# A change to a kernel

A Trainium2 kernel in Tile. Each change is traced through the code before it is run; then its result is given, and at the end why.

## The inputs

From the reference program:

~~~python
kernel_name = 'mk_seq_postln_d1_jaxref_r4_6ea376'
~~~

The reference program's inputs, by name, type and shape:

~~~text
L0_attn_x: float32 [1, 4096, 256]
L0_attn_Wqkv_w: float32 [256, 256]
L0_attn_Wqkv_b: float32 [256]
L0_attn_U: float32 [16, 32]
L0_attn_Wo_w: float32 [256, 256]
L0_ffn_w1_w: float32 [1024, 256]
L0_ffn_w1_s: float32 [1024]
L0_ffn_w2_w: float32 [1024, 256]
L0_ffn_w2_s: float32 [1024]
L0_ffn_h1_w: float32 [1024, 1024]
L0_ffn_h1_s: float32 [1024]
L0_ffn_h2_w: float32 [1024, 1024]
L0_ffn_h2_s: float32 [1024]
L0_ffn_w3_w: float32 [256, 1024]
L0_ffn_w3_s: float32 [256]
~~~

## The kernel

This version passes the check below.

~~~python
from contextlib import ExitStack
import concourse.bass as bass
import concourse.tile as tile
from concourse import mybir
from concourse.bass import ts
from concourse.masks import make_identity
from concourse._compat import with_exitstack
F32 = mybir.dt.float32
BF16 = mybir.dt.bfloat16
AF = mybir.ActivationFunctionType
ALU = mybir.AluOpType
AX = mybir.AxisListType
PSUM = bass.MemoryType.PSUM
P = 128
N = 4096
D = 256
H = 16
DK = D // H
HALF = DK // 2
NT = N // P
NG = 4
QB = 512
NQB = N // QB
NKT = N // P
DH = 1024
NC = DH // P
BT = 4
VROW = H * (DK + 1) + 16
ROUND = 12582912.0
LN_EPS = 1e-5
@with_exitstack
def attn_ffn_kernel(
    ctx: ExitStack,
    tc: tile.TileContext,
    x: bass.AP,
    wqkvT: bass.AP,
    bqkv: bass.AP,
    uT: bass.AP,
    woT: bass.AP,
    w1T: bass.AP,
    s1: bass.AP,
    w2T: bass.AP,
    s2: bass.AP,
    h1T: bass.AP,
    hs1: bass.AP,
    h2T: bass.AP,
    hs2: bass.AP,
    w3T: bass.AP,
    s3: bass.AP,
    cos: bass.AP,
    sin: bass.AP,
    blockmask: bass.AP,
    out: bass.AP,
):
    nc = tc.nc
    x_t = x.rearrange("(t p) d -> p t d", p=P)
    out_t = out.rearrange("(t p) d -> p t d", p=P)
    const = ctx.enter_context(tc.tile_pool(name="const", bufs=1))
    stat = ctx.enter_context(tc.tile_pool(name="stat", bufs=4))
    ident = const.tile([P, P], F32, name="ident")
    make_identity(nc, ident)
    identb = const.tile([P, P], BF16, name="identb")
    make_identity(nc, identb)
    ones = const.tile([P, P], F32, name="ones")
    nc.gpsimd.memset(ones, 1.0)
    eps = const.tile([P, 1], F32, name="eps")
    nc.gpsimd.memset(eps, LN_EPS)
    y_all = const.tile([P, NT, D], F32, name="y_all")
    sgn_qkv = const.tile([P, 2, D], BF16, name="sgn_qkv")
    alpha_qkv = const.tile([P, D], F32, name="alpha_qkv")
    sgn_o = const.tile([P, 2, D], BF16, name="sgn_o")
    alpha_o = const.tile([P, D], F32, name="alpha_o")
    bias_bc = const.tile([P, D], F32, name="bias_bc")
    s3_bc = const.tile([P, D], F32, name="s3_bc")
    nc.gpsimd.dma_start(out=bias_bc, in_=bqkv.partition_broadcast(P))
    nc.gpsimd.dma_start(out=s3_bc, in_=s3.partition_broadcast(P))
    scales = {}
    for name, src in (("s1", s1), ("s2", s2), ("hs1", hs1), ("hs2", hs2)):
        scales[name] = const.tile([P, NC], F32, name=f"sc_{name}")
        nc.gpsimd.dma_start(out=scales[name], in_=src)
    w1_sb = const.tile([P, 2, DH], F32, name="w1_sb")
    w2_sb = const.tile([P, 2, DH], F32, name="w2_sb")
    w3_sb = const.tile([P, NC, D], F32, name="w3_sb")
    def ternary(pool, psum, wT, sgn, alpha):
        w = pool.tile([P, 2, D], F32, name="tw")
        nc.sync.dma_start(out=w, in_=wT.rearrange("(k p) o -> p k o", p=P))
        wabs = pool.tile([P, 2, D], F32, name="tabs")
        nc.scalar.activation(wabs, w, AF.Abs)
        ps = psum.tile([P, 512], F32, name="ps_mm")
        for k in range(2):
            nc.tensor.matmul(
                ps[:, :D], lhsT=ones, rhs=wabs[:, k, :], start=(k == 0), stop=(k == 1)
            )
        nc.vector.tensor_scalar(alpha, ps[:, :D], 1.0 / D, None, ALU.mult)
        tot = pool.tile([P, 1], F32, name="ttot")
        nc.vector.tensor_reduce(tot, ps[:, :D], AX.X, ALU.add)
        th = pool.tile([P, 1], F32, name="tth")
        nc.vector.tensor_scalar(th, tot, 1.0 / (D * D), 0.05, ALU.mult, ALU.mult)
        nth = pool.tile([P, 1], F32, name="tnth")
        nc.vector.tensor_scalar(nth, th, -1.0, None, ALU.mult)
        neg = pool.tile([P, 2, D], F32, name="tneg")
        nc.vector.tensor_scalar(neg, w, nth, None, ALU.is_le)
        nc.vector.scalar_tensor_tensor(sgn, w, th, neg, ALU.is_ge, ALU.subtract)
    def quantize(quantp, src):
        ma = stat.tile([P, BT], F32, name="ma")
        nc.vector.tensor_reduce(ma, src, AX.X, ALU.max, apply_absolute_value=True)
        nc.vector.tensor_scalar(ma, ma, 1e-6, None, ALU.max)
        ma7 = stat.tile([P, BT], F32, name="ma7")
        nc.vector.tensor_scalar(ma7, ma, 1.0 / 7.0, None, ALU.mult)
        rec = stat.tile([P, BT], F32, name="rec")
        nc.vector.reciprocal(rec, ma)
        t = quantp.tile([P, BT, D], F32, name="qtmp")
        nc.vector.tensor_tensor(t, src, rec.unsqueeze(2).broadcast_to([P, BT, D]), ALU.mult)
        nc.vector.tensor_scalar(t, t, 7.0, ROUND, ALU.mult, ALU.add)
        nc.vector.tensor_scalar(t, t, ROUND, -8.0, ALU.subtract, ALU.max)
        q = quantp.tile([P, BT, D], BF16, name="qint")
        nc.vector.tensor_scalar(q, t, 7.0, None, ALU.min)
        return q, ma7
    def quant_linear(quantp, src, sgn, psum_t, psum, evacuate):
        q, ma7 = quantize(quantp, src)
        pt = psum_t.tile([P, 2, BT, P], BF16, name="ps_t")
        for k in range(2):
            for i in range(BT):
                nc.tensor.transpose(pt[:, k, i, :], q[:, i, ts(k, P)], identb)
        qT = quantp.tile([P, 2, BT, P], BF16, name="qT")
        nc.scalar.copy(qT, pt)
        for i0 in range(0, BT, 2):
            ps = psum.tile([P, 512], F32, name="ps_mm")
            for i in range(i0, i0 + 2):
                for k in range(2):
                    nc.tensor.matmul(
                        ps[:, ts(i - i0, D)],
                        lhsT=qT[:, k, i, :],
                        rhs=sgn[:, k, :],
                        start=(k == 0),
                        stop=(k == 1),
                    )
            for i in range(i0, i0 + 2):
                evacuate(i, ps[:, ts(i - i0, D)], ma7[:, i : i + 1])
    with ExitStack() as actx:
        big = actx.enter_context(tc.tile_pool(name="big", bufs=1))
        kpool = actx.enter_context(tc.tile_pool(name="kpool", bufs=2))
        rot = actx.enter_context(tc.tile_pool(name="rot", bufs=1))
        v_all = big.tile([P, NT, VROW], F32, name="v_all")
        v_chunk = v_all[:, :, : H * (DK + 1)].rearrange("p t (c e) -> p t c e", e=DK + 1)
        nc.gpsimd.memset(v_chunk[:, :, :, DK : DK + 1], 1.0)
        nc.gpsimd.memset(v_all[:, :, H * (DK + 1) :], 0.0)
        cos_q = big.tile([P, NT, HALF], F32, name="cos_q")
        sin_q = big.tile([P, NT, HALF], F32, name="sin_q")
        cos_k = big.tile([P, 2, H, HALF], F32, name="cos_k")
        sin_k = big.tile([P, 2, H, HALF], F32, name="sin_k")
        for src, tq, tk in ((cos, cos_q, cos_k), (sin, sin_q, sin_k)):
            nc.gpsimd.dma_start(out=tq, in_=src.rearrange("(t p) f -> p t f", p=P))
            nc.gpsimd.dma_start(out=tk, in_=src.rearrange("(a p c) f -> p a c f", a=2, p=P))
        gmat = big.tile([64, NG, 32], F32, name="gmat")
        k_nat = [big.tile([P, H, NG, 32], F32, name=f"k_nat{a}") for a in range(2)]
        m_aug = [big.tile([P, BT, NG, 32], F32, name=f"m_aug{i}") for i in range(2)]
        for a in range(2):
            nc.vector.memset(k_nat[a], 0.0)
            nc.gpsimd.memset(m_aug[a], 0.0)
            nc.vector.memset(k_nat[a][:, :, :, DK : DK + 1], -1.0)
        with ExitStack() as pctx:
            xin = pctx.enter_context(tc.tile_pool(name="xin", bufs=2))
            quantp = pctx.enter_context(tc.tile_pool(name="quantA", bufs=2))
            prep = pctx.enter_context(tc.tile_pool(name="prep", bufs=1))
            psum_t = pctx.enter_context(tc.tile_pool(name="psA_t", bufs=2, space=PSUM))
            psum = pctx.enter_context(tc.tile_pool(name="psA", bufs=4, space=PSUM))
            ternary(prep, psum, wqkvT, sgn_qkv, alpha_qkv)
            ternary(prep, psum, woT, sgn_o, alpha_o)
            ut = prep.tile([32, DK], F32, name="ut")
            nc.sync.dma_start(out=ut, in_=uT)
            mask = prep.tile([64, NG * 32], F32, name="mask")
            nc.sync.dma_start(out=mask, in_=blockmask)
            ut4 = prep.tile([32, NG, DK], F32, name="ut4")
            nc.gpsimd.tensor_copy(ut4, ut.unsqueeze(1).broadcast_to([32, NG, DK]))
            utp = prep.tile([32, NG, 32], F32, name="utp")
            nc.gpsimd.memset(utp, 0.0)
            nc.gpsimd.tensor_copy(
                utp[:, :, :DK], ut.unsqueeze(1).broadcast_to([32, NG, DK])
            )
            psg = psum.tile([P, 512], F32, name="ps_mm")
            nc.tensor.matmul(
                psg[:64, :P],
                lhsT=ut4.rearrange("r j e -> r (j e)"),
                rhs=utp.rearrange("r j e -> r (j e)"),
                start=True,
                stop=True,
            )
            nc.vector.tensor_tensor(
                gmat.rearrange("p j e -> p (j e)"), psg[:64, :P], mask, ALU.mult
            )
            for b in range(NT // BT):
                xb = xin.tile([P, BT, D], F32, name="xb")
                nc.sync.dma_start(out=xb, in_=x_t[:, ts(b, BT), :])
                def evacuate(i, ps, ma7, b=b):
                    nc.vector.scalar_tensor_tensor(
                        v_chunk[:, b * BT + i, :, :DK],
                        ps.rearrange("p (c e) -> p c e", e=DK),
                        ma7,
                        alpha_qkv.rearrange("p (c e) -> p c e", e=DK),
                        ALU.mult,
                        ALU.mult,
                    )
                    nc.gpsimd.tensor_tensor(
                        v_chunk[:, b * BT + i, :, :DK],
                        v_chunk[:, b * BT + i, :, :DK],
                        bias_bc.rearrange("p (c e) -> p c e", e=DK),
                        ALU.add,
                    )
                quant_linear(quantp, xb, sgn_qkv, psum_t, psum, evacuate)
        nc.sync.dma_start(out=w1_sb, in_=w1T.rearrange("(k p) o -> p k o", p=P))
        nc.sync.dma_start(out=w2_sb, in_=w2T.rearrange("(k p) o -> p k o", p=P))
        nc.sync.dma_start(out=w3_sb, in_=w3T.rearrange("(k p) o -> p k o", p=P))
        qpool = actx.enter_context(tc.tile_pool(name="qpool", bufs=3))
        ppool = actx.enter_context(tc.tile_pool(name="ppool", bufs=4))
        ps_sc = actx.enter_context(tc.tile_pool(name="ps_sc", bufs=2, space=PSUM))
        ps_av = actx.enter_context(tc.tile_pool(name="ps_av", bufs=1, space=PSUM))
        ps_1 = actx.enter_context(tc.tile_pool(name="ps_1", bufs=3, space=PSUM))
        def rotate(eng, lo, hi, even, odd, c, s, shape, key):
            t = [rot.tile(shape, F32, name=f"{key}{i}") for i in range(4)]
            eng.tensor_tensor(t[0], even, c, ALU.mult)
            eng.tensor_tensor(t[1], odd, s, ALU.mult)
            eng.tensor_tensor(lo, t[0], t[1], ALU.subtract)
            eng.tensor_tensor(t[2], even, s, ALU.mult)
            eng.tensor_tensor(t[3], odd, c, ALU.mult)
            eng.tensor_tensor(hi, t[2], t[3], ALU.add)
        def key_steps(g, kT):
            def rotate_keys(a):
                for j in range(NG):
                    src = v_chunk[:, 2 * (NG * g + j) + a]
                    rotate(
                        nc.gpsimd,
                        k_nat[a][:, :, j, :HALF],
                        k_nat[a][:, :, j, HALF:DK],
                        src[:, :, 0:DK:2],
                        src[:, :, 1:DK:2],
                        cos_k[:, a],
                        sin_k[:, a],
                        [P, H, HALF],
                        "rk",
                    )
            def transpose_keys(a, c0):
                ps = ps_1.tile([P, 512], F32, name="ps1")
                for i in range(4):
                    nc.tensor.transpose(
                        ps[:, ts(i, P)],
                        k_nat[a][:, c0 + i].rearrange("p j e -> p (j e)"),
                        ident,
                    )
                nc.vector.tensor_copy(kT[:, (a * H + c0) * P : (a * H + c0 + 4) * P], ps)
            steps = []
            for a in range(2):
                steps.append(lambda a=a: rotate_keys(a))
                for c0 in range(0, H, 4):
                    steps.append(lambda a=a, c0=c0: transpose_keys(a, c0))
            return steps
        def queries(g, qb):
            qn = rot.tile([P, BT, NG, DK], F32, name="qn")
            src = v_chunk[:, ts(qb, BT), ts(g, NG), :]
            c = cos_q[:, ts(qb, BT)].unsqueeze(2).broadcast_to([P, BT, NG, HALF])
            s = sin_q[:, ts(qb, BT)].unsqueeze(2).broadcast_to([P, BT, NG, HALF])
            rotate(
                nc.gpsimd,
                qn[:, :, :, :HALF],
                qn[:, :, :, HALF:],
                src[:, :, :, 0:DK:2],
                src[:, :, :, 1:DK:2],
                c,
                s,
                [P, BT, NG, HALF],
                "rq",
            )
            ps = ps_1.tile([P, 512], F32, name="ps1")
            for i in range(BT):
                nc.tensor.transpose(
                    ps[:64, ts(i, P)], qn[:, i].rearrange("p j e -> p (j e)"), ident
                )
            qr = rot.tile([64, QB], F32, name="qr")
            nc.vector.tensor_copy(qr, ps[:64, :])
            ps2 = ps_1.tile([P, 512], F32, name="ps1")
            nc.tensor.matmul(
                ps2, lhsT=gmat.rearrange("p j e -> p (j e)"), rhs=qr, start=True, stop=True
            )
            qT = qpool.tile([P, QB], F32, name="qT_s")
            nc.vector.tensor_copy(qT, ps2)
            return qT
        def max_steps(qT, kT, aug):
            qa = qpool.tile([P, QB], F32, name="qa")
            state = {}
            def step(i):
                qt, ck = divmod(i, NKT // 4)
                if ck == 0:
                    state["mx"] = stat.tile([P, NG, NKT // 4], F32, name="mx")
                mx = state["mx"]
                for j in range(NG):
                    ps = ps_1.tile([P, 512], F32, name="ps1")
                    nc.tensor.matmul(
                        ps,
                        lhsT=qT[32 * j : 32 * j + 32, ts(qt, P)],
                        rhs=kT[32 * j : 32 * j + 32, ts(ck, 512)],
                        start=True,
                        stop=True,
                    )
                    nc.vector.tensor_reduce(mx[:, j, ck : ck + 1], ps, AX.X, ALU.max)
                if ck == NKT // 4 - 1:
                    nc.vector.tensor_reduce(aug[:, qt, :, DK : DK + 1], mx, AX.X, ALU.max)
                if i == NKT - 1:
                    ps = ps_1.tile([P, 512], F32, name="ps1")
                    for k in range(BT):
                        nc.tensor.transpose(
                            ps[:, ts(k, P)], aug[:, k].rearrange("p j e -> p (j e)"), ident
                        )
                    nc.vector.tensor_tensor(qa, qT, ps, ALU.add)
            return qa, [lambda i=i: step(i) for i in range(NKT)]
        def attend(g, qb, qa, kT, others):
            av = ps_av.tile([P, QB], F32, name="av")
            def weigh(kt, probs):
                a, c = divmod(kt, H)
                for j in range(NG):
                    nc.tensor.matmul(
                        av[32 * j : 32 * j + 32, :],
                        lhsT=v_all[
                            :,
                            2 * (NG * g + j) + a,
                            c * (DK + 1) : c * (DK + 1) + 32,
                        ],
                        rhs=probs[j // 2][:, j % 2, :],
                        start=(kt == 0),
                        stop=(kt == NKT - 1),
                    )
            last = None
            for kt in range(NKT):
                probs = []
                for pair in range(2):
                    sc = ps_sc.tile([P, 2, QB], F32, name="sc")
                    for jj in range(2):
                        r = 32 * (2 * pair + jj)
                        nc.tensor.matmul(
                            sc[:, jj, :],
                            lhsT=kT[r : r + 32, ts(kt, P)],
                            rhs=qa[r : r + 32, :],
                            start=True,
                            stop=True,
                        )
                    pr = ppool.tile([P, 2, QB], F32, name="pr")
                    nc.scalar.activation(pr, sc, AF.Exp)
                    probs.append(pr)
                for f in others.get(kt, ()):
                    f()
                if last is not None:
                    weigh(kt - 1, last)
                last = probs
            weigh(NKT - 1, last)
            ya = qpool.tile([P, QB], F32, name="ya")
            nc.vector.tensor_copy(ya, av)
            ps = ps_1.tile([P, BT, NG, 32], F32, name="ps1")
            for i in range(BT):
                nc.tensor.transpose(
                    ps[:, i].rearrange("p j e -> p (j e)"), ya[:, ts(i, P)], ident
                )
            den = stat.tile([P, BT, NG], F32, name="den")
            nc.vector.reciprocal(den, ps[:, :, :, DK])
            nc.vector.tensor_tensor(
                y_all[:, ts(qb, BT), g * 64 : (g + 1) * 64].rearrange(
                    "p t (j e) -> p t j e", e=DK
                ),
                ps[:, :, :, :DK],
                den.unsqueeze(3).broadcast_to([P, BT, NG, DK]),
                ALU.mult,
            )
        blocks = [(g, qb) for g in range(NG) for qb in range(NQB)]
        kTs = {0: kpool.tile([P, N], F32, name="kT")}
        for f in key_steps(0, kTs[0]):
            f()
        qTs = {0: queries(*blocks[0])}
        qa, steps = max_steps(qTs[0], kTs[0], m_aug[0])
        for f in steps:
            f()
        qTs[1] = queries(*blocks[1])
        for n, (g, qb) in enumerate(blocks):
            others = {}
            next_qa = None
            if n + 1 < len(blocks):
                next_qa, steps = max_steps(
                    qTs.pop(n + 1), kTs[blocks[n + 1][0]], m_aug[(n + 1) % 2]
                )
                for i, f in enumerate(steps):
                    others.setdefault(i, []).append(f)
            if n + 2 < len(blocks):
                def make(n=n):
                    qTs[n + 2] = queries(*blocks[n + 2])
                others[NKT // 2].append(make)
            if qb == NQB - 3 and g + 1 < NG:
                kTs[g + 1] = kpool.tile([P, N], F32, name="kT")
                for i, f in enumerate(key_steps(g + 1, kTs[g + 1])):
                    others[2 * i].append(f)
            attend(g, qb, qa, kTs[g], others)
            qa = next_qa
    with ExitStack() as fctx:
        wpool = fctx.enter_context(tc.tile_pool(name="wpool", bufs=1))
        xpool = fctx.enter_context(tc.tile_pool(name="xpool", bufs=3))
        quantp = fctx.enter_context(tc.tile_pool(name="quantC", bufs=2))
        hpool = fctx.enter_context(tc.tile_pool(name="hpool", bufs=2))
        tmp = fctx.enter_context(tc.tile_pool(name="tmp", bufs=2))
        psum_t = fctx.enter_context(tc.tile_pool(name="psC_t", bufs=2, space=PSUM))
        psum = fctx.enter_context(tc.tile_pool(name="psC", bufs=6, space=PSUM))
        h1_sb = wpool.tile([P, NC, DH], F32, name="h1_sb")
        h2_sb = wpool.tile([P, NC, DH], F32, name="h2_sb")
        def load_x(b):
            xb = xpool.tile([P, BT, D], F32, name="xs")
            nc.sync.dma_start(out=xb, in_=x_t[:, ts(b, BT), :])
            return xb
        xs = {b: load_x(b) for b in range(2)}
        for sb, src in ((h1_sb, h1T), (h2_sb, h2T)):
            for k in range(0, NC, 2):
                nc.sync.dma_start(
                    out=sb[:, k : k + 2, :],
                    in_=src[k * P : (k + 2) * P, :].rearrange("(k p) o -> p k o", p=P),
                )
        def layernorm(t):
            mv = stat.tile([P, BT, 2], F32, name="mv")
            for i in range(BT):
                st = stat.tile([P, 6], F32, name="st")
                nc.vector.bn_stats(st, t[:, i, :])
                nc.vector.bn_aggr(mv[:, i, :], st)
            sd = stat.tile([P, BT], F32, name="sd")
            nc.scalar.activation(sd, mv[:, :, 1], AF.Sqrt, bias=eps)
            rs = stat.tile([P, BT], F32, name="rs")
            nc.vector.reciprocal(rs, sd)
            for i in range(BT):
                nc.vector.tensor_scalar(
                    t[:, i, :],
                    t[:, i, :],
                    mv[:, i, 0:1],
                    rs[:, i : i + 1],
                    ALU.subtract,
                    ALU.mult,
                )
        def front(b):
            xb = xs[b]
            def evacuate(i, ps, ma7):
                o = tmp.tile([P, D], F32, name="o")
                nc.vector.scalar_tensor_tensor(o, ps, ma7, alpha_o, ALU.mult, ALU.mult)
                nc.gpsimd.tensor_tensor(xb[:, i, :], xb[:, i, :], o, ALU.add)
            quant_linear(quantp, y_all[:, ts(b, BT), :], sgn_o, psum_t, psum, evacuate)
            layernorm(xb)
            xT = tmp.tile([P, 2, BT * P], F32, name="xT")
            for k in range(2):
                ps = psum.tile([P, 512], F32, name="ps_mm")
                for i in range(BT):
                    nc.tensor.transpose(ps[:, ts(i, P)], xb[:, i, ts(k, P)], ident)
                nc.vector.tensor_copy(xT[:, k, :], ps)
            return xT
        def product(w, o, src, nk):
            ps = psum.tile([P, 512], F32, name="ps_mm")
            for k in range(nk):
                nc.tensor.matmul(
                    ps,
                    lhsT=w[:, k, ts(o, P)],
                    rhs=src[:, k, :],
                    start=(k == 0),
                    stop=(k == nk - 1),
                )
            return ps
        xT = front(0)
        for b in range(NT // BT):
            ha = hpool.tile([P, NC, BT * P], F32, name="h")
            for o in range(NC):
                pa = product(w1_sb, o, xT, 2)
                pb = product(w2_sb, o, xT, 2)
                gate = tmp.tile([P, BT * P], F32, name="gate")
                nc.scalar.activation(gate, pa, AF.Silu, scale=scales["s1"][:, o : o + 1])
                nc.vector.scalar_tensor_tensor(
                    ha[:, o, :], pb, scales["s2"][:, o : o + 1], gate, ALU.mult, ALU.mult
                )
            if b + 2 < NT // BT:
                xs[b + 2] = load_x(b + 2)
            if b + 1 < NT // BT:
                xT = front(b + 1)
            for w, s in ((h1_sb, "hs1"), (h2_sb, "hs2")):
                hb = hpool.tile([P, NC, BT * P], F32, name="h")
                for o in range(NC):
                    ps = product(w, o, ha, NC)
                    nc.scalar.activation(
                        hb[:, o, :], ps, AF.Gelu, scale=scales[s][:, o : o + 1]
                    )
                ha = hb
            xb = xs.pop(b)
            for i0 in range(0, BT, 2):
                ps = psum.tile([P, 512], F32, name="ps_mm")
                for i in range(2):
                    for k in range(NC):
                        nc.tensor.matmul(
                            ps[:, ts(i, D)],
                            lhsT=ha[:, k, ts(i0 + i, P)],
                            rhs=w3_sb[:, k, :],
                            start=(k == 0),
                            stop=(k == NC - 1),
                        )
                f = tmp.tile([P, 2, D], F32, name="f")
                nc.vector.tensor_tensor(
                    f,
                    ps.rearrange("p (i d) -> p i d", d=D),
                    s3_bc.unsqueeze(1).broadcast_to([P, 2, D]),
                    ALU.mult,
                )
                nc.gpsimd.tensor_tensor(
                    xb[:, i0 : i0 + 2, :], xb[:, i0 : i0 + 2, :], f, ALU.add
                )
            layernorm(xb)
            nc.sync.dma_start(out=out_t[:, ts(b, BT), :], in_=xb)
def kernel(**inputs):
    import numpy as np
    import concourse.bacc as bacc
    from concourse.bass_utils import run_bass_kernel_spmd
    a = {k.removeprefix("L0_"): np.asarray(v) for k, v in inputs.items()}
    inv = (1.0 / np.float32(10000.0) ** (np.arange(HALF, dtype=np.float32) / np.float32(HALF)))
    ang = np.arange(N, dtype=np.float32)[:, None] * inv.astype(np.float32)
    head_of_row = np.arange(64) // DK
    head_of_col = np.arange(P) // 32
    same = head_of_row[:, None] == head_of_col[None, :]
    def per_partition(s):
        return s.reshape(NC, P).T
    arrays = {
        "x": a["attn_x"].reshape(N, D),
        "wqkvT": a["attn_Wqkv_w"].T,
        "bqkv": a["attn_Wqkv_b"].reshape(1, D),
        "uT": a["attn_U"].T,
        "woT": a["attn_Wo_w"].T,
        "w1T": a["ffn_w1_w"].T,
        "s1": per_partition(a["ffn_w1_s"]),
        "w2T": a["ffn_w2_w"].T,
        "s2": per_partition(a["ffn_w2_s"]),
        "h1T": a["ffn_h1_w"].T,
        "hs1": per_partition(a["ffn_h1_s"]),
        "h2T": a["ffn_h2_w"].T,
        "hs2": per_partition(a["ffn_h2_s"]),
        "w3T": a["ffn_w3_w"].T,
        "s3": a["ffn_w3_s"].reshape(1, D),
        "cos": np.cos(ang.astype(np.float64)).astype(np.float32),
        "sin": np.sin(ang.astype(np.float64)).astype(np.float32),
        "blockmask": np.where(same, np.float32(DK**-0.5), np.float32(0.0)),
    }
    nc = bacc.Bacc("TRN2", target_bir_lowering=False, num_devices=1)
    in_map, args = {}, []
    for name, v in arrays.items():
        v = np.ascontiguousarray(v)
        in_map[f"in_{name}"] = v
        args.append(
            nc.dram_tensor(f"in_{name}", v.shape, mybir.dt.from_np(v.dtype), kind="ExternalInput").ap()
        )
    o = nc.dram_tensor("out_0", (N, D), F32, kind="ExternalOutput").ap()
    with tile.TileContext(nc) as tc:
        attn_ffn_kernel(tc, *args, o)
    r = run_bass_kernel_spmd(nc, [in_map], core_ids=[0])
    return r.results[0]["out_0"].reshape(1, N, D)
~~~

## The check

Each version is built for the chip and then run in the instruction-level simulator with its race detector on. The run must end, and the outputs must be finite and agree with the reference within bounds. A version can fail by a data race, a semaphore race, a deadlock, NaN or inf, wrong values, a read of memory that it has not written, or a refusal by the build. The simulator fills memory that was never written with NaN and refuses most reads of bytes that still belong to an earlier tile. Tile gives a tile its slot at its first write; tiles of one tag take their slots in the order in which the code first writes them, while other ready work may be reordered; a deadlock over slots is found when the kernel is built.

## Change 1, to the kernel above

~~~diff
--- before.py
+++ after.py
@@ -80,7 +80,6 @@
         nc.gpsimd.dma_start(out=scales[name], in_=src)
     w1_sb = const.tile([P, 2, DH], F32, name="w1_sb")
     w2_sb = const.tile([P, 2, DH], F32, name="w2_sb")
-    w3_sb = const.tile([P, NC, D], F32, name="w3_sb")
     def ternary(pool, psum, wT, sgn, alpha):
         w = pool.tile([P, 2, D], F32, name="tw")
         nc.sync.dma_start(out=w, in_=wT.rearrange("(k p) o -> p k o", p=P))
@@ -139,7 +138,6 @@
                 evacuate(i, ps[:, ts(i - i0, D)], ma7[:, i : i + 1])
     with ExitStack() as actx:
         big = actx.enter_context(tc.tile_pool(name="big", bufs=1))
-        kpool = actx.enter_context(tc.tile_pool(name="kpool", bufs=2))
         rot = actx.enter_context(tc.tile_pool(name="rot", bufs=1))
         v_all = big.tile([P, NT, VROW], F32, name="v_all")
         v_chunk = v_all[:, :, : H * (DK + 1)].rearrange("p t (c e) -> p t c e", e=DK + 1)
@@ -155,6 +153,9 @@
         gmat = big.tile([64, NG, 32], F32, name="gmat")
         k_nat = [big.tile([P, H, NG, 32], F32, name=f"k_nat{a}") for a in range(2)]
         m_aug = [big.tile([P, BT, NG, 32], F32, name=f"m_aug{i}") for i in range(2)]
+        q_head = [big.tile([P, NG, QB], F32, name=f"q_head{i}") for i in range(3)]
+        for i in range(3):
+            nc.gpsimd.memset(q_head[i], 0.0)
         for a in range(2):
             nc.vector.memset(k_nat[a], 0.0)
             nc.gpsimd.memset(m_aug[a], 0.0)
@@ -210,8 +211,8 @@
                 quant_linear(quantp, xb, sgn_qkv, psum_t, psum, evacuate)
         nc.sync.dma_start(out=w1_sb, in_=w1T.rearrange("(k p) o -> p k o", p=P))
         nc.sync.dma_start(out=w2_sb, in_=w2T.rearrange("(k p) o -> p k o", p=P))
-        nc.sync.dma_start(out=w3_sb, in_=w3T.rearrange("(k p) o -> p k o", p=P))
-        qpool = actx.enter_context(tc.tile_pool(name="qpool", bufs=3))
+        kpool = actx.enter_context(tc.tile_pool(name="kpool", bufs=2))
+        qpool = actx.enter_context(tc.tile_pool(name="qpool", bufs=2))
         ppool = actx.enter_context(tc.tile_pool(name="ppool", bufs=4))
         ps_sc = actx.enter_context(tc.tile_pool(name="ps_sc", bufs=2, space=PSUM))
         ps_av = actx.enter_context(tc.tile_pool(name="ps_av", bufs=1, space=PSUM))
@@ -254,7 +255,7 @@
                 for c0 in range(0, H, 4):
                     steps.append(lambda a=a, c0=c0: transpose_keys(a, c0))
             return steps
-        def queries(g, qb):
+        def queries(g, qb, qh):
             qn = rot.tile([P, BT, NG, DK], F32, name="qn")
             src = v_chunk[:, ts(qb, BT), ts(g, NG), :]
             c = cos_q[:, ts(qb, BT)].unsqueeze(2).broadcast_to([P, BT, NG, HALF])
@@ -281,11 +282,10 @@
             nc.tensor.matmul(
                 ps2, lhsT=gmat.rearrange("p j e -> p (j e)"), rhs=qr, start=True, stop=True
             )
-            qT = qpool.tile([P, QB], F32, name="qT_s")
-            nc.vector.tensor_copy(qT, ps2)
-            return qT
-        def max_steps(qT, kT, aug):
-            qa = qpool.tile([P, QB], F32, name="qa")
+            for j in range(NG):
+                strip = slice(32 * j, 32 * j + 32)
+                nc.scalar.copy(qh[strip, j, :], ps2[strip, :])
+        def max_steps(qh, kT, aug):
             state = {}
             def step(i):
                 qt, ck = divmod(i, NKT // 4)
@@ -296,8 +296,8 @@
                     ps = ps_1.tile([P, 512], F32, name="ps1")
                     nc.tensor.matmul(
                         ps,
-                        lhsT=qT[32 * j : 32 * j + 32, ts(qt, P)],
-                        rhs=kT[32 * j : 32 * j + 32, ts(ck, 512)],
+                        lhsT=qh[:, j, ts(qt, P)],
+                        rhs=kT[:, ts(ck, 512)],
                         start=True,
                         stop=True,
                     )
@@ -310,9 +310,13 @@
                         nc.tensor.transpose(
                             ps[:, ts(k, P)], aug[:, k].rearrange("p j e -> p (j e)"), ident
                         )
-                    nc.vector.tensor_tensor(qa, qT, ps, ALU.add)
-            return qa, [lambda i=i: step(i) for i in range(NKT)]
-        def attend(g, qb, qa, kT, others):
+                    for j in range(NG):
+                        strip = slice(32 * j, 32 * j + 32)
+                        nc.vector.tensor_tensor(
+                            qh[strip, j, :], qh[strip, j, :], ps[strip, :], ALU.add
+                        )
+            return [lambda i=i: step(i) for i in range(NKT)]
+        def attend(g, qb, qh, kT, others):
             av = ps_av.tile([P, QB], F32, name="av")
             def weigh(kt, probs):
                 a, c = divmod(kt, H)
@@ -334,11 +338,10 @@
                 for pair in range(2):
                     sc = ps_sc.tile([P, 2, QB], F32, name="sc")
                     for jj in range(2):
-                        r = 32 * (2 * pair + jj)
                         nc.tensor.matmul(
                             sc[:, jj, :],
-                            lhsT=kT[r : r + 32, ts(kt, P)],
-                            rhs=qa[r : r + 32, :],
+                            lhsT=kT[:, ts(kt, P)],
+                            rhs=qh[:, 2 * pair + jj, :],
                             start=True,
                             stop=True,
                         )
@@ -372,30 +375,27 @@
         kTs = {0: kpool.tile([P, N], F32, name="kT")}
         for f in key_steps(0, kTs[0]):
             f()
-        qTs = {0: queries(*blocks[0])}
-        qa, steps = max_steps(qTs[0], kTs[0], m_aug[0])
-        for f in steps:
+        queries(*blocks[0], q_head[0])
+        for f in max_steps(q_head[0], kTs[0], m_aug[0]):
             f()
-        qTs[1] = queries(*blocks[1])
+        queries(*blocks[1], q_head[1])
         for n, (g, qb) in enumerate(blocks):
             others = {}
-            next_qa = None
             if n + 1 < len(blocks):
-                next_qa, steps = max_steps(
-                    qTs.pop(n + 1), kTs[blocks[n + 1][0]], m_aug[(n + 1) % 2]
+                steps = max_steps(
+                    q_head[(n + 1) % 3], kTs[blocks[n + 1][0]], m_aug[(n + 1) % 2]
                 )
                 for i, f in enumerate(steps):
                     others.setdefault(i, []).append(f)
             if n + 2 < len(blocks):
-                def make(n=n):
-                    qTs[n + 2] = queries(*blocks[n + 2])
-                others[NKT // 2].append(make)
+                others[NKT // 2].append(
+                    lambda n=n: queries(*blocks[n + 2], q_head[(n + 2) % 3])
+                )
             if qb == NQB - 3 and g + 1 < NG:
                 kTs[g + 1] = kpool.tile([P, N], F32, name="kT")
                 for i, f in enumerate(key_steps(g + 1, kTs[g + 1])):
                     others[2 * i].append(f)
-            attend(g, qb, qa, kTs[g], others)
-            qa = next_qa
+            attend(g, qb, q_head[n % 3], kTs[g], others)
     with ExitStack() as fctx:
         wpool = fctx.enter_context(tc.tile_pool(name="wpool", bufs=1))
         xpool = fctx.enter_context(tc.tile_pool(name="xpool", bufs=3))
@@ -406,6 +406,7 @@
         psum = fctx.enter_context(tc.tile_pool(name="psC", bufs=6, space=PSUM))
         h1_sb = wpool.tile([P, NC, DH], F32, name="h1_sb")
         h2_sb = wpool.tile([P, NC, DH], F32, name="h2_sb")
+        w3_sb = wpool.tile([P, NC, D], F32, name="w3_sb")
         def load_x(b):
             xb = xpool.tile([P, BT, D], F32, name="xs")
             nc.sync.dma_start(out=xb, in_=x_t[:, ts(b, BT), :])
@@ -417,6 +418,7 @@
                     out=sb[:, k : k + 2, :],
                     in_=src[k * P : (k + 2) * P, :].rearrange("(k p) o -> p k o", p=P),
                 )
+        nc.sync.dma_start(out=w3_sb, in_=w3T.rearrange("(k p) o -> p k o", p=P))
         def layernorm(t):
             mv = stat.tile([P, BT, 2], F32, name="mv")
             for i in range(BT):
~~~

### Trace

1. Hunks in order.
 - `w3_sb` leaves `const` (8192 B per partition).
 - `kpool` leaves its place before `rot`.
 - `q_head0..2` (`[P, NG, QB]` F32) join `big`, zeroed by GpSimd.
 - The early w3 load goes. `kpool` (2) opens after `pctx`, and `qpool` drops to 2 buffers.
 - `queries` takes `qh`, and four ScalarE copies replace the `qT_s` copy.
 - `max_steps` contracts over 128 rows and adds the max in place, strip by strip.
 - `attend` uses full-height `kT` and `qh[:, 2 * pair + jj, :]`.
 - The block loop indexes `q_head` mod 3.
 - `w3_sb` and its load move to `wpool` in the FFN phase.

2. Space in the attention phase, bytes per partition.
 - `const`: 512+256+512+32 (eps, padded) + 32768 (`y_all`) + 6×1024 + 4×32 + 2×8192 = 56736.
 - `stat`: (ma, ma7, rec, mv, st, sd, rs at 32 each = 224; mx 128; den 64) × 4 = 1664.
 - `big`: `v_all` 32×288×4 = 36864; the cos and sin tiles 4096; gmat 512; k_nat 16384; m_aug 4096; q_head 3×8192 = 24576. Sum 86528.
 - `rot`: eight 512 B tiles, qn 1024, qr 2048 = 7168.
 - Base: 152096. After `pctx`: kpool 32768, qpool (`ya` only) 2×2048 = 4096, ppool 16384, total 205344.
 - The Trainium skill gives about 208 KiB, or 212992, usable. The margin is 7648.
 - During `pctx` the base carries xin 8192, quantA 16384 and prep about 7584, total about 184256. It fits.

3. Space in the FFN phase, which lies nearer the limit.
 - wpool 65536+8192 = 73728; xpool 12288; quantC 16384; hpool 32768; tmp (1024+4096+2048+2048)×2 = 18432. Sum 153600.
 - With const 56736 and stat 1664 the total is 212000, which is 992 under 212992.
 - The old version had 64928+1664+145408 = 212000 as well. The 8192 bytes only changed pool, so this peak does not grow.

4. Who writes `q_head` before the first matmul reads all 128 rows of a head plane? `nc.gpsimd.memset(q_head[i], 0.0)` covers every byte of each of the three tiles. `nc.scalar.copy(qh[strip, j, :], ps2[strip, :])` then fills only rows 32j..32j+31 of plane j. The other 96 rows stay zero, since the only other writer, the max add, uses the same `strip, j`. For j=3 the strip is rows 96..127. No unwritten byte is read.

5. Does the full contraction give the old product? `kT` holds transposes of `k_nat[a][:, c]` with 4×32 = 128 columns. `k_nat` is memset to zero, column `DK` to -1, and columns 0..15 are filled by `rotate`, so all 128 rows are written and finite. `transpose_keys` covers (a*16+c0)*128 over a=0,1 and c0=0,4,8,12, hence columns 0..4095. Rows of other heads meet zero in `qh`. The sum equals the 32-row one.

6. Is row 16 of each strip right at each moment? `ps2` comes from `gmat`, [64,128]. `utp` is zero at e ≥ 16, so gmat columns e=16..31 are zero within each head and the copy leaves row 16 at zero. The maxima therefore see raw scores.
 At i=31 the transposed `aug` has only column `DK` nonzero, and row 32j+16 gains the max. With -1 in the key this yields score minus max, as before. Each refill by `queries` writes the whole 32-row strip, so an old max does not persist.

7. Is the max added while an earlier step still needs the raw value? The add is in `if i == NKT - 1`, after the four matmuls of i=31 and their reductions in the code. VectorE's write to `qh` is a write after PE's reads, which Tile tracks. The transposes also read `aug` column `DK` for qt=3, written just above when ck=7. Ordered.

8. Rotation mod 3.
 - Before the loop: block 0 in q_head[0] with its max; block 1 raw in q_head[1].
 - n=0: attend reads [0], steps work on [1], `queries` of block 2 at kt=16 writes [2].
 - n=1: attend [1], steps [2], block 3 into [0], last read by attend 0.
 - n=16: attend [1], steps [2], block 18 into [0], last read at n=15.
 - n=30: attend [0], steps [1], no further queries. n=31: attend [1], `others` empty.
 The three indices never coincide. The old contents of the written tile were last read one block earlier, and Tile makes the copy wait for those reads. The lambda binds `n=n`, and `q_head[(n + 2) % 3]` uses that binding.

9. Could the fixed tiles deadlock? They have one lifetime each in `big` and never wait for a slot. The new ScalarE copies come in the code after Exp of kt=16. They need `ps2`, which needs `qr` from VectorE, the transposes and GpSimd's rotation. None of these needs a later Exp. The reads `weigh(kt - 1, last)` need only the Exp of kt=15, already ahead in the code. `ps_1` still has three slots, and `queries` uses two of them; earlier max tiles are released by VectorE reductions that do not wait for these copies. No cycle appears.

10. Operand legality. ScalarE reads PSUM in fp32 and writes SBUF at partitions 0/32/64/96, same start on both sides. The VectorE add has one PSUM input, within the Trainium skill's limit of one, and one SBUF input in the same quadrant as its output. The matmul operands are `lhsT` [128,128] with `rhs` [128,512], and each output is 512 fp32, one bank. `sc[:, jj, :]` starts on a bank boundary. PSUM pools hold 4+1+3 = 8 banks, as before. The removed row tiles only lessen concurrent PE writes.

11. Moving `kpool` behind `pctx`: `kT` may lie on bytes of xin, quantA or prep. Its first write is `transpose_keys`, after reads of `v_chunk`, and Tile orders a reused region after the release of its old tiles. `kTs[g+1]` is created at qb=5; attend g at qb=7 needs it for the maxima. The ten key steps run at kt=0..18 of qb=5, so they precede. Two slots suffice: kT2 needs kT0's, last read at (0,7).

12. `qpool` now serves only `ya`, one per block, read by four transposes and then free; two slots are enough. No reader of `qT_s` or `qa` as a tile remains. `w3_sb` is read only in the FFN loop, after its DMA into `wpool` in the same scope; `w3T` is [1024, 256], giving [P, 8, 256]. It closes.

13. Weighing: no fault was found. The riskiest new access is the full-height read `qh[:, j, ts(qt, P)]`, which relies on off-strip zeros; it is closed by the memset and by both later writers using `qh[strip, j, :]`. The remaining risk is the tight but unchanged FFN space total. The forecast is a pass.

Verdict before the run: it passes the check (chance of passing: 91 in 100).

### Result

The version passed the check.

## Why change 1 passed

A near version was refused by the build:

~~~text
ValueError: Not enough space for pool "prep" with 7.40625 kb per partition, max_allocated=0 in MemoryType.SB. There was 3.3125 kb per partition left
  Pool allocated at kernel.py:167
  line 556, in kernel: attn_ffn_kernel(tc, *args, o)
~~~

From that version to this one:

~~~diff
--- before.py
+++ after.py
@@ -139,5 +139,4 @@
     with ExitStack() as actx:
         big = actx.enter_context(tc.tile_pool(name="big", bufs=1))
-        kpool = actx.enter_context(tc.tile_pool(name="kpool", bufs=2))
         rot = actx.enter_context(tc.tile_pool(name="rot", bufs=1))
         v_all = big.tile([P, NT, VROW], F32, name="v_all")
@@ -213,4 +212,5 @@
         nc.sync.dma_start(out=w1_sb, in_=w1T.rearrange("(k p) o -> p k o", p=P))
         nc.sync.dma_start(out=w2_sb, in_=w2T.rearrange("(k p) o -> p k o", p=P))
+        kpool = actx.enter_context(tc.tile_pool(name="kpool", bufs=2))
         qpool = actx.enter_context(tc.tile_pool(name="qpool", bufs=2))
         ppool = actx.enter_context(tc.tile_pool(name="ppool", bufs=4))
~~~

The narrowest point is SBUF space. The change adds 24576 bytes per partition of `q_head` to `big`, which stays open while `xin`, `quantA` and `prep` are allocated. The line that keeps this legal is `kpool = actx.enter_context(tc.tile_pool(name="kpool", bufs=2))` standing after the `pctx` block. The 32768 bytes of `kT` then never coexist with those three pools.

Counted from the code, `const`, `stat`, `big` and `rot` take 152096 bytes. With `xin` 8192, `quantA` 16384 and `prep` 7584 the peak is 184256.

The near version opens `kpool` first: 152096+32768+8192+16384 = 209440 before `prep`. Its message says 7.40625 kb (7584 bytes) were wanted and 3.3125 kb (3392) were left, so `prep` overflowed by 4192. The message and this count together put the limit near 212832. The rule, that open pools must fit in a partition, comes from the message; the SBUF skill page gives about 208 KiB.

After `pctx` the total is 205344. It fits because `w3_sb` also left `const`; another 8192 there would give 213536 (not run).

The full-height matmuls stay exact because `nc.gpsimd.memset(q_head[i], 0.0)` zeroes the rows outside each strip, and later writers touch only `qh[strip, j, :]`.

On a chip. No chip run of this version is shown, and a pass in the simulator leaves that open.

The trace in hindsight. The forecast was right. Step 2 decided it: it sums the `pctx` phase at 184256 without `kpool`, and the recount agrees, as do 205344 there and 212000 in step 3. It did not add up what the old `kpool` position would cost, 217024, and step 13 put the zero rows first rather than that placement.

The limit of 212992 in steps 2 and 3 is the skill page's rounded figure. The message with these counts implies about 212832, so the margins are nearer 7488 than "7648" and 832 than "992"; no verdict moves.

The pass settles, for the simulator, the doubts over the mod 3 rotation, the ScalarE copies, the reuse of `pctx` bytes and the FFN total.

To carry over. When a change adds long-lived SBUF tiles, sum the open pools separately for each phase in bytes, and check whether a large pool is opened before or after a temporary scope it need not overlap.
